# A change to a kernel

A Trainium2 kernel in raw Bass. Each change is traced through the code before it is run; then its result is given, and at the end why.

## The inputs

From the reference program:

~~~python
kernel_name = 'mk_decoder_preln_d4_seqx_r4_24ebf9'
~~~

The reference program's inputs, by name, type and shape:

~~~text
x: float32 [2, 1024, 256]
ctx_1024: float32 [2, 77, 256]
mask_BxS_ff1: float32 [2, 1024]
mask_BxS2_ik0: int32 [2, 77]
L0_attn_w_q: float32 [256, 256]
L0_attn_w_k: float32 [256, 256]
L0_attn_w_v: float32 [256, 256]
L0_attn_w_o: float32 [256, 256]
L0_xattn_Ws: float32 [256, 256]
L0_xattn_W: float32 [256, 256]
L0_xattn_w: float32 [256, 1]
L0_xattn_b: float32 [1, 256]
L0_xattn_Wcw: float32 [1, 256]
L0_xattn_bcw: float32 [1]
L0_xattn_Wcb: float32 [1, 256]
L0_xattn_bcb: float32 [1]
L0_ffn_Wr: float32 [256, 8]
L0_ffn_br: float32 [8]
L0_ffn_W1: float32 [8, 256, 512]
L0_ffn_b1: float32 [8, 512]
L0_ffn_W2: float32 [8, 512, 256]
L0_ffn_b2: float32 [8, 256]
L1_attn_Wk: float32 [256, 256]
L1_attn_bk: float32 [256]
L1_attn_Wq: float32 [256, 256]
L1_attn_bq: float32 [256]
L1_attn_Wv: float32 [256, 256]
L1_attn_bv: float32 [256]
L1_attn_Wp: float32 [256, 256]
L1_attn_bp: float32 [256]
L1_xattn_Wq: float32 [256, 256]
L1_xattn_Wk: float32 [256, 256]
L1_xattn_Wv: float32 [256, 256]
L1_xattn_Wcq: float32 [256, 256]
L1_xattn_Wck: float32 [256, 256]
L1_xattn_Wcv: float32 [256, 256]
L1_xattn_gamma: float32 [256]
L1_xattn_beta: float32 [256]
L1_xattn_W1: float32 [256, 256]
L1_xattn_b1: float32 [256]
L1_ffn_w1: float32 [1024, 256]
L1_ffn_b1: float32 [1024]
L1_ffn_w2: float32 [256, 1024]
L1_ffn_b2: float32 [256]
L2_attn_q_w: float32 [256, 256]
L2_attn_k_w: float32 [256, 256]
L2_attn_v_w: float32 [256, 256]
L2_attn_Wq: float32 [16, 16, 16]
L2_attn_Wk: float32 [16, 16, 16]
L2_attn_g_w: float32 [256, 256]
L2_attn_g_b: float32 [256]
L2_attn_base_decay_logits: float32 [16, 16]
L2_attn_out_w: float32 [256, 256]
L2_attn_out_b: float32 [256]
L2_attn_ln_g: float32 [256]
L2_attn_ln_b: float32 [256]
L2_xattn_Wq: float32 [256, 256]
L2_xattn_bq: float32 [256]
L2_xattn_Wk: float32 [256, 16]
L2_xattn_bk: float32 [16]
L2_xattn_Wv: float32 [256, 16]
L2_xattn_bv: float32 [16]
L2_xattn_Wo: float32 [256, 256]
L2_xattn_bo: float32 [256]
L2_ffn_W_in: float32 [2040, 256]
L2_ffn_b_in: float32 [2040]
L2_ffn_W_out: float32 [256, 2040]
L3_attn_Wq: float32 [256, 1024]
L3_attn_Wk: float32 [256, 1024]
L3_attn_Wv: float32 [256, 1024]
L3_attn_Wb: float32 [256, 8]
L3_attn_Wa: float32 [256, 8]
L3_attn_A_log: float32 [8]
L3_attn_dt_bias: float32 [8]
L3_attn_Wg: float32 [256, 1024]
L3_attn_o_norm_w: float32 [128]
L3_attn_Wo: float32 [1024, 256]
L3_attn_W_fc: float32 [256, 1024]
L3_attn_W_proj: float32 [1024, 256]
L3_xattn_Wqkv: float32 [256, 768]
L3_xattn_bqkv: float32 [768]
L3_xattn_Wqkv_aux: float32 [256, 768]
L3_xattn_bqkv_aux: float32 [768]
L3_xattn_Wo: float32 [256, 256]
L3_xattn_bo: float32 [256]
L3_xattn_g: float32 [16]
L3_ffn_router_w: float32 [8, 256]
L3_ffn_rg: float32 [8, 256, 1024]
L3_ffn_ru: float32 [8, 256, 1024]
L3_ffn_rd: float32 [8, 1024, 256]
L3_ffn_sg: float32 [256, 2048]
L3_ffn_su: float32 [256, 2048]
L3_ffn_sd: float32 [2048, 256]
~~~

## The kernel

This version passes the check below. Parts that the changes do not touch are left out, as marked.

~~~python
from contextlib import ExitStack
import numpy as np
import concourse.bass as bass
from concourse import mybir
P = 128
B = 2
S = 1024
N = B * S
NT = N // P
ST = S // P
D = 256
KC = D // P
S2 = 77
# ... lines 14 to 25 left out
    def sb(self, name, shape, dt=F32):
        return self.enter_context(self.nc.sbuf_tensor(f"{self.name}_{name}", shape, dt))
    def ps(self, name, shape, dt=F32):
# ... lines 29 to 43 left out
        def sb(name, shape, dt=F32):
            return ctx.enter_context(nc.sbuf_tensor(name, shape, dt))
# ... lines 46 to 72 left out
def norm_transpose(c, name, src, dst_tok=None, dst_T=None, eps=1e-5, gamma=None, beta=None, rms=False, ahead=()):
    nc = c.nc
    PAIRS = NT // 2
    with Stage(nc, name) as st:
# ... lines 77 to 80 left out
        shift = st.sb("shift", [P, NT])
        rows = dst_tok if dst_tok is not None else st.sb("rows", [P, NT, D])
        gb = st.sb("gb", [P, 2, 1, D])
        tp = st.ps("tp", [P, 4, 512])
        s = {n: st.sem(n) for n in ("ahead_in", "affine_in", "var", "std", "shaped", "scaled", "ready", "turned", "copied")}
        affine = gamma is not None
        with nc.Block() as block:
# ... lines 88 to 95 left out
            def _(dve):
# ... lines 97 to 102 left out
                if rms:
                    dve.tensor_tensor(shift[:], mv[:, :, 0], mv[:, :, 0], ALU.mult)
                    dve.drain()
                    dve.tensor_tensor(mv[:, :, 1], mv[:, :, 1], shift[:], ALU.add)
# ... lines 107 to 111 left out
                dve.scalar_tensor_tensor(out=shift[:], in0=mv[:, :, 0], scalar=0.0 if rms else -1.0, in1=rstd[:],
# ... lines 113 to 116 left out
                for pr in range(PAIRS + 2):
                    if pr < PAIRS:
                        for t in (2 * pr, 2 * pr + 1):
                            last = dve.tensor_scalar(rows[:, t, :], src[:, t, :], rstd[:, t:t + 1], shift[:, t:t + 1], ALU.mult, ALU.add)
# ... lines 121 to 133 left out
            if dst_T is not None:
                @block.tensor
                def _(pe):
                    for pr in range(PAIRS):
                        pe.wait_ge(s["ready"], pr + 1)
                        if pr >= 4:
                            pe.wait_ge(s["copied"], pr - 3)
                        for k in range(KC):
                            for j in range(2):
                                last = pe.transpose(tp[:, pr % 4, (2 * k + j) * P:(2 * k + j + 1) * P],
# ... lines 144 to 146 left out
            def _(act):
                act.wait_ge(s["var"], 1)
                act.activation(std[:], std[:], ACT.Sqrt).then_inc(s["std"], 1)
                if dst_T is not None:
                    for pr in range(PAIRS):
                        act.wait_ge(s["turned"], pr + 1)
                        act.activation(dst_T[:, :, 2 * pr * P:2 * (pr + 1) * P], tp[:, pr % 4, :].rearrange("p (k n) -> p k n", k=KC),
                                       ACT.Copy).then_inc(s["copied"], 1)
def project_add(c, name, src, w, bias=None):
    nc = c.nc
    PAIRS = NT // 2
    with Stage(nc, name) as st:
# ... lines 159 to 161 left out
        tp = st.ps("tp", [P, 2, 512])
        out = st.ps("out", [P, 4, 512])
        s = {n: st.sem(n) for n in ("w_in", "turned", "rowT", "mult", "added")}
# ... lines 165 to 167 left out
        with nc.Block() as block:
# ... lines 169 to 173 left out
            def _(pe):
                for pr in range(PAIRS + 1):
                    if pr < PAIRS:
                        if pr >= 2:
                            pe.wait_ge(s["rowT"], pr - 1)
                        for k in range(KC):
                            for j in range(2):
                                last = pe.transpose(tp[:, pr % 2, (2 * k + j) * P:(2 * k + j + 1) * P],
# ... lines 182 to 196 left out
            def _(act):
                for pr in range(PAIRS):
# ... lines 199 to 201 left out
                    act.activation(rowT[:, pr % 2].rearrange("p k j n -> p (k j n)"), tp[:, pr % 2, :], ACT.Copy).then_inc(s["rowT"], 1)
# ... lines 203 to 221 left out
def self_attention(c, name, wqk, wv, ao, causal_after, rope, bias, bv=None):
# ... lines 223 to 228 left out
    with Stage(nc, name) as st:
# ... lines 230 to 253 left out
        ps = st.ps("ps", [P, 8, 512])
        names = ("w_in", "c_in", "x_ready", "init", "proj", "rot", "sum", "v_mm", "v_ready",
                 "mx_mm", "mx_done", "nm", "p1", "rest", "p2", "p3", "qm", "stack", "stacked", "sc", "ex", "dg", "pv", "oT_ready", "o_T", "o_done", "pv_used")
# ... lines 257 to 273 left out
        with nc.Block() as block:
# ... lines 275 to 325 left out
            def _(pe):
                pe.wait_ge(s["init"], 1)
                with pe.Fori(0, B) as bi:
                    with pe.Fori(0, NC4) as ci:
# ... lines 330 to 407 left out
                        def weigh(n):
                            qh, kt = n // (2 * ST), n // 2 % ST
                            pe.wait_ge(s["ex"], it * NU2 + (n + 2))
                            if sums_alone(n):
                                pe.sem_inc(s["pv"], 2)
# ... lines 413 to 435 left out
                            last.then_inc(s["pv"], 2)
# ... lines 437 to 467 left out
            def _(act):
                with act.Fori(0, B * NC4) as it:
# ... lines 470 to 484 left out
                    for n in range(NU2):
# ... lines 486 to 489 left out
                        if n >= 4:
                            act.wait_ge(s["pv"], it * NU2 + (n - 3))
# ... lines 492 to 501 left out
            def _(dve):
# ... lines 503 to 505 left out
                with dve.Fori(0, B) as bi:
                    with dve.Fori(0, NC4) as ci:
# ... lines 508 to 556 left out
                        def finish(qh):
                            dve.wait_ge(s["pv"], it * NU2 + NU2 // LH * (qh + 1))
# ... lines 559 to 571 left out
                        for n in range(NU2):
# ... lines 573 to 578 left out
                            if causal_after and 0 <= j < 4:
                                dve.wait_ge(s["ex"], it * NU2 + (n + 1))
                                if n >= 4:
                                    dve.wait_ge(s["pv"], it * NU2 + (n - 3))
# ... lines 583 to 601 left out
        ps = st.ps("ps", [P, 8, 512])
        w_in, proj_a, proj_v, free_a, free_v = (st.sem(n) for n in ("w_in", "proj_a", "proj_v", "free_a", "free_v"))
# ... lines 604 to 620 left out
        bank = {"a": 0, "v": 4}
# ... lines 622 to 658 left out
    def sb(n, shape):
        return ctx.enter_context(c.nc.sbuf_tensor(f"{name}_{n}", shape, F32))
# ... lines 661 to 676 left out
        ps = st.ps("ps", [P, 8, 512])
# ... lines 678 to 720 left out
        ps = st.ps("ps", [P, 4, 512])
        w_sb = st.sb("w", [P, KC, M])
        b_sb = st.sb("b", [P, M])
        w_in, mult, out = st.sem("w_in"), st.sem("mult"), st.sem("out")
# ... lines 725 to 767 left out
def additive_attention(c, name, feat, feT, txb, sw, sb_rows):
# ... lines 769 to 771 left out
    with Stage(nc, name) as st:
# ... lines 773 to 789 left out
        names = ("w_in", "init", "tanh", "z", "row", "rho_read", "turned", "nmax", "exp", "sums", "gate", "added")
        s = {n: st.sem(n, primed=n in ("z", "row", "rho_read", "exp",)) for n in names}
# ... lines 792 to 794 left out
        with nc.Block() as block:
# ... lines 796 to 807 left out
            def _(act):
                act.wait_ge(s["w_in"], total)
                with act.Fori(0, B) as bi:
# ... lines 811 to 823 left out
                    last.then_inc(s["exp"], 1)
# ... lines 825 to 829 left out
            def _(dve):
# ... lines 831 to 836 left out
                with dve.Fori(0, B) as bi:
# ... lines 838 to 852 left out
                    dve.wait_ge(s["exp"], bi + 2)
# ... lines 854 to 870 left out
            def _(pe):
                pe.wait_ge(s["init"], 1)
                with pe.Fori(0, B) as bi:
# ... lines 874 to 881 left out
                    pe.wait_ge(s["exp"], bi + 1)
# ... lines 883 to 890 left out
        ps = st.ps("ps", [P, 2, 512])
        w_in, mult, out = st.sem("w_in"), st.sem("mult"), st.sem("out")
# ... lines 893 to 912 left out
def route(c, name, srcT, w, wgt, bias=None, top=1, slot=None):
    nc = c.nc
    with Stage(nc, name) as st:
# ... lines 916 to 928 left out
        before = st.sb("before", [P, NT, E])
# ... lines 930 to 932 left out
        names = ("w_in", "mult", "lT_ready", "turned", "shifted", "exp", "chosen", "counted", "rank_ready")
# ... lines 934 to 939 left out
        with nc.Block() as block:
# ... lines 941 to 970 left out
            def _(act):
                act.wait_ge(s["shifted"], 1)
                act.activation(p_[:], p_[:], ACT.Exp).then_inc(s["exp"], 1)
            @block.vector
            def _(dve):
# ... lines 976 to 1003 left out
                if top == 1:
                    dve.wait_ge(s["exp"], 1)
# ... lines 1006 to 1014 left out
                dve.wait_ge(s["exp"], 1)
# ... lines 1016 to 1055 left out
        ps = st.ps("ps", [P, 8, 512])
# ... lines 1057 to 1172 left out
        ps = st.ps("ps", [P, 8, 512])
# ... lines 1174 to 1341 left out
def add_expert_bias(c, name, wgt, b2):
    nc = c.nc
    with Stage(nc, name) as st:
# ... lines 1345 to 1347 left out
        ps = st.ps("ps", [P, 4, 512])
        w_in, turned, copied, mult, added = (st.sem(n) for n in ("w_in", "turned", "copied", "mult", "added"))
        with nc.Block() as block:
# ... lines 1351 to 1355 left out
            def _(pe):
# ... lines 1357 to 1360 left out
                pe.wait_ge(copied, 1)
# ... lines 1362 to 1366 left out
            def _(act):
                act.wait_ge(turned, 1)
                act.activation(wT[:].rearrange("e (n q) -> e n q", n=4), tps[0:E, :, :], ACT.Copy).then_inc(copied, 1)
# ... lines 1370 to 1374 left out
def softplus_attention(c, name, qT, kT, v, out):
# ... lines 1376 to 1378 left out
    with Stage(nc, name) as st:
        la = st.sb("la", [P, R, 512])
        wt = st.sb("wt", [P, R, 512])
        ps = st.ps("ps", [P, R, 512])
        po = st.ps("po", [P, 2, 2, 512])
        s = {n: st.sem(n) for n in ("score", "abs", "log", "w", "pv", "read")}
# ... lines 1385 to 1388 left out
        with nc.Block() as block:
            @block.tensor
            def _(pe):
                def scores(u):
# ... lines 1393 to 1398 left out
                    last.then_inc(s["score"], 1)
                def weigh(u):
                    b, qb, j = units[u]
                    o = order.index((b, qb))
                    if j == 0 and o >= 2:
                        pe.wait_ge(s["read"], o - 1)
# ... lines 1405 to 1409 left out
                    last.then_inc(s["pv"], 1)
# ... lines 1411 to 1416 left out
            def _(act):
                for u in range(len(units)):
                    act.wait_ge(s["score"], u + 1)
# ... lines 1420 to 1428 left out
            def _(dve):
                def copy_out(o):
                    b, qb = order[o]
                    dve.wait_ge(s["pv"], blocks[(b, qb)][-1] + 1)
                    dve.tensor_copy(out[:, b * ST + 4 * qb:b * ST + 4 * qb + 4, :].rearrange("p (g t) d -> p g (t d)", g=2),
                                    po[:, o % 2, :, :]).then_inc(s["read"], 1)
                for u, (b, qb, j) in enumerate(units):
                    dve.wait_ge(s["abs"], u + 1)
                    if u >= R:
                        dve.wait_ge(s["pv"], u - R + 1)
# ... lines 1439 to 1453 left out
def softmax_attention(c, name, qT, kT, v, out, resid, causal):
    nc = c.nc
    with Stage(nc, name) as st:
# ... lines 1457 to 1461 left out
        ps = st.ps("ps", [P, 2, 2, 512])
        pTp = st.ps("pTp", [P, 2, 512])
        po = st.ps("po", [P, 2, 512])
        s = {n: st.sem(n) for n in ("mask", "score", "nmax", "exp", "turned", "copied", "pv", "out")}
# ... lines 1466 to 1468 left out
        with nc.Block() as block:
# ... lines 1470 to 1476 left out
            def _(pe):
                def scores(t):
                    k0, nk = keys(t)
                    if t >= 2:
                        pe.wait_ge(s["exp"], t - 1)
# ... lines 1482 to 1486 left out
                    last.then_inc(s["score"], 1)
                def turn(t):
                    k0, nk = keys(t)
                    pe.wait_ge(s["exp"], t + 1)
                    if t >= 1:
                        pe.wait_ge(s["copied"], t)
# ... lines 1493 to 1497 left out
                def weigh(t):
                    k0, nk = keys(t)
                    nj = (nk + P - 1) // P
                    pe.wait_ge(s["copied"], t + 1)
# ... lines 1502 to 1507 left out
                    last.then_inc(s["pv"], 1)
# ... lines 1509 to 1516 left out
            def _(act):
                def exponent(t):
# ... lines 1519 to 1522 left out
                    act.activation(p_[:, t % 2, 0:nk], ps[:, t % 2].rearrange("p g n -> p (g n)")[:, 0:nk], ACT.Exp, scale=D ** -0.5,
                                   bias=nm[:, t % 2, 1:2], accum_out=total[:, t % 3, 0:1]).then_inc(s["exp"], 1)
                def copy(t):
                    k0, nk = keys(t)
                    act.wait_ge(s["turned"], t + 1)
                    if t >= 2:
                        act.wait_ge(s["pv"], t - 1)
                    rows = min(nk, P)
                    cols = (nk + P - 1) // P * P
                    act.activation(pT[0:rows, t % 2, 0:cols], pTp[:].rearrange("p g n -> p (g n)")[0:rows, 0:cols],
                                   ACT.Copy).then_inc(s["copied"], 1)
# ... lines 1534 to 1539 left out
            def _(dve):
                dve.wait_ge(s["mask"], 1)
                def top(t):
                    k0, nk = keys(t)
                    dve.wait_ge(s["score"], t + 1)
# ... lines 1545 to 1552 left out
                def finish(t):
                    dve.wait_ge(s["exp"], t + 1)
                    dve.reciprocal(total[:, t % 3, 1:2], total[:, t % 3, 0:1])
                    dve.drain()
                    dve.wait_ge(s["pv"], t + 1)
# ... lines 1558 to 1588 left out
        ps = st.ps("ps", [P, 8])
        w_in, summed, total = st.sem("w_in"), st.sem("summed"), st.sem("total")
# ... lines 1591 to 1613 left out
def quantized_ffn(c, name, r, w1q, s1, w2q, s2, b1, b2):
# ... lines 1615 to 1617 left out
    with Stage(nc, name) as st:
# ... lines 1619 to 1629 left out
        tp = st.ps("tp", [P, 2, 1024], BF16)
        ps = st.ps("ps", [P, 2, 2, 512])
# ... lines 1632 to 1639 left out
        with nc.Block() as block:
# ... lines 1641 to 1701 left out
            def _(pe):
                for q_s, t_s, qT_s, m_s, h_s, nk, wide in ((s["q"], s["turned"], s["qT"], s["mult"], s["h"], KC, True),
                                                           (s["q2"], s["turned2"], s["qT2"], s["mult2"], s["added"], FC, False)):
                    for t in range(NT + 1):
                        if t < NT:
# ... lines 1707 to 1709 left out
                            for k in range(nk):
                                last = pe.transpose(tp[:, t % 2, k * P:(k + 1) * P], q[:, t % 2, k * P:(k + 1) * P], idb[:])
# ... lines 1712 to 1724 left out
            def _(act):
                def copy(t, turned, mult, qT_s, width):
# ... lines 1727 to 1729 left out
                    act.activation(qT[:, t % 2, 0:width], tp[:, t % 2, 0:width], ACT.Copy).then_inc(qT_s, 1)
# ... lines 1731 to 1748 left out
        ps = st.ps("ps", [P, 2, 4, 512])
        w_in, mult_q, mult_k, out_q, out_k = (st.sem(n) for n in ("w_in", "mult_q", "mult_k", "out_q", "out_k"))
# ... lines 1751 to 1789 left out
        s = {n: st.sem(n, primed=n in ("kv", "y_out", "qM", "gathered",)) for n in names}
        U = KC * DH
        with nc.Block() as block:
            @block.sync
            def _(sp):
                load_weights(sp, [(dl[:], decay_logits), (sg[:, 0], spread), (sg[:, 1], gather)], s["w_in"])
                sp.wait_ge(s["w_in"], 48)
            @block.tensor
            def _(pe):
                pe.wait_ge(s["w_in"], 48)
                with pe.Fori(0, B) as bi:
                    def copies(u):
                        k, d = u // DH, u % DH
                        pe.wait_ge(s["kv"], bi * U + u if u >= 2 else bi * U + 1)
                        for h in range(2):
                            last = pe.matmul(vb[:, u % 2, h, :], sg[:, 0, d, :], vT[:, k, bass.ds(bi * S + h * 512, 512)],
                                             start=True, stop=True)
                        last.then_inc(s["spread"], 1)
                    def sums(u):
                        k, d = u // DH, u % DH
                        if d == 0:
                            pe.wait_ge(s["y_out"], bi * KC + 1)
                        pe.wait_ge(s["qM"], bi * U + (u + 2))
                        for h in range(2):
                            last = pe.matmul(y[:, k, h, :], sg[:, 1, d, :], qM[:, u % 2, h * 512:(h + 1) * 512],
                                             start=(d == 0), stop=(d == DH - 1))
                        last.then_inc(s["gathered"], 1)
                    for u in range(U + 2):
                        if u < U:
                            copies(u)
                        if u >= 2:
                            sums(u - 2)
            @block.vector
            def _(dve):
                dve.wait_ge(s["decay"], 1)
                with dve.Fori(0, B) as bi:
                    for u in range(U):
                        k, d = u // DH, u % DH
                        dve.wait_ge(s["spread"], bi * U + (u + 1))
                        dve.tensor_tensor(kv[:, u % 2, :].rearrange("p (h n) -> p h n", h=2),
                                          kT[:, k, bass.ds(bi * S, S)].rearrange("p (h n) -> p h n", h=2), vb[:, u % 2], ALU.mult).then_inc(s["kv"], 1)
                        dve.drain()
                        dve.wait_ge(s["qM"], bi * U + u if u >= 2 else bi * U + 1)
                        dve.tensor_tensor_scan(M[:, u % 2, :], dl[:, k:k + 1].broadcast_to([P, S]), kv[:, u % 2, :], 0.0,
                                               ALU.mult, ALU.add).then_inc(s["M"], 1)
            @block.gpsimd
            def _(pool):
                with pool.Fori(0, B) as bi:
                    for u in range(U):
                        k = u // DH
                        pool.wait_ge(s["q"], bi + 1)
                        pool.wait_ge(s["M"], bi * U + (u + 1))
                        pool.wait_ge(s["gathered"], bi * U + u if u >= 2 else bi * U + 1)
                        pool.tensor_tensor(qM[:, u % 2, :], M[:, u % 2, :], qb[:, k, :], ALU.mult).then_inc(s["qM"], 1)
            @block.scalar
            def _(act):
                act.wait_ge(s["w_in"], 48)
                act.activation(dl[:], dl[:], ACT.Sigmoid).then_inc(s["decay"], 1)
                with act.Fori(0, B) as bi:
                    act.activation(qb[:], qT[:, :, bass.ds(bi * S, S)], ACT.Copy).then_inc(s["q"], 1)
                    for k in range(KC):
                        act.wait_ge(s["gathered"], bi * U + ((k + 1) * DH + 1))
                        act.activation(vT[:, k, bass.ds(bi * S, S)].rearrange("p (h n) -> p h n", h=2), y[:, k], ACT.Copy).then_inc(s["y_out"], 1)
CROSS_CHUNKS = 5
VS = DH + 1
def cross_chunk_heads(ch):
    return ch * P // S2, min((ch * P + P - 1) // S2, P // DH - 1)
def cross_heads(c, name, qT, kT, v, out, clip=None):
    nc = c.nc
    HK = P // DH
    HG = HK // 2
    W = HK * S2
    WP = CROSS_CHUNKS * P
    VW = 3 * VS
    with Stage(nc, name) as st:
        hm = st.sb("hm", [P, HG])
        kb = st.sb("kb", [P, KC, B, HG, S2])
        vb = st.sb("vb", [P, KC, CROSS_CHUNKS, B, VW])
        sc = st.sb("sc", [P, 2, HK, S2])
        ex = st.sb("ex", [P, 2, WP])
# ... lines 1870 to 1879 stand in the diff
        pieces = []
        for h in range(H):
            k, hd = h // HK, h % HK
            for ch in range(CROSS_CHUNKS):
                a, z = max(hd * S2, ch * P), min((hd + 1) * S2, ch * P + P)
                if a < z:
                    col = (hd - cross_chunk_heads(ch)[0]) * VS
                    pieces.append((vb[a - ch * P:z - ch * P, k, ch, :, col:col + DH],
                                   v[a - hd * S2:z - hd * S2, :, h * DH:(h + 1) * DH]))
        V_IN = 16 * len(pieces)
        with nc.Block() as block:
            @block.sync
            def _(sp):
                sp.dma_start(hm[:], c.dram["head_mask"][:, 0:HG]).then_inc(s["w_in"], 16)
                sp.dma_start(vb[:].rearrange("p k c b n -> p (k c b n)"), c.dram["cross_ones"]).then_inc(s["v_zero"], 16)
                sp.wait_ge(s["v_zero"], 16)
                for dst, src in pieces:
                    sp.dma_start(dst, src).then_inc(s["v_in"], 16)
                sp.wait_ge(s["w_in"], 16)
# ... lines 1899 to 1904 stand in the diff
                        pool.wait_ge(s["mx"], u + 1)
                        m = mx[:, u % 2, :].rearrange("p (h a) -> p h a", a=1).broadcast_to([P, HK, S2])
                        pool.tensor_tensor(sc[:, u % 2], sc[:, u % 2], m, ALU.subtract).then_inc(s["shift"], 1)
# ... lines 1908 to 1917 stand in the diff
                                         kb[rows, k, t // ST].rearrange("p h n -> p (h n)"), start=True, stop=True)
                    last.then_inc(s["score"], 1)
                def turn(u):
                    pe.wait_ge(s["exp"], u + 1)
                    if u >= 1:
                        pe.wait_ge(s["copied"], u)
                    for ch in range(CROSS_CHUNKS):
                        last = pe.transpose(tp[:, ch // 4, (ch % 4) * P:(ch % 4 + 1) * P], ex[:, u % 2, ch * P:(ch + 1) * P], c.ident[:])
                    last.then_inc(s["turned"], 1)
                def weigh(u):
                    t, k = units[u]
                    if u == 0:
                        pe.wait_ge(s["v_in"], V_IN)
                    pe.wait_ge(s["copied"], u + 1)
                    if t >= 2 and k == 0:
                        pe.wait_ge(s["out"], t - 1)
                    for ch in range(CROSS_CHUNKS):
                        h0, h1 = cross_chunk_heads(ch)
                        a, z = (k * HK + h0) * VS, (k * HK + h1 + 1) * VS
                        last = pe.matmul(po[:, t % 2, a:z], eT[:, u % 2, ch * P:(ch + 1) * P], vb[:, k, ch, t // ST, 0:z - a],
                                         start=(k == 0 and ch == 0), stop=(ch == CROSS_CHUNKS - 1), skip_group_check=True)
                    last.then_inc(s["pv"], 1)
                for u in range(U + 2):
                    if u < U:
                        scores(u)
                    if 1 <= u <= U:
                        turn(u - 1)
                    if u >= 2:
                        weigh(u - 2)
            @block.scalar
            def _(act):
                act.wait_ge(s["padded"], 1)
                def copy(u):
                    act.wait_ge(s["turned"], u + 1)
                    if u >= 2:
                        act.wait_ge(s["pv"], u - 1)
                    act.activation(eT[:, u % 2, :], tp[:].rearrange("p a n -> p (a n)")[:, 0:WP], ACT.Copy).then_inc(s["copied"], 1)
                for u in range(U + 1):
                    if u < U:
                        act.wait_ge(s["shift"], u + 1)
                        if u >= 2:
                            act.wait_ge(s["turned"], u - 1)
                        act.activation(ex[:, u % 2, 0:W], sc[:, u % 2].rearrange("p h n -> p (h n)"), ACT.Exp,
                                       scale=DH ** -0.5).then_inc(s["exp"], 1)
                    if u >= 1:
                        copy(u - 1)
            @block.vector
            def _(dve):
                dve.wait_ge(s["w_in"], 16)
                for k in range(KC):
                    for b in range(B):
                        keys = kT[:, k:k + 1, b * S2:(b + 1) * S2].broadcast_to([P, HG, S2])
                        mask = hm[:].rearrange("p (h a) -> p h a", a=1).broadcast_to([P, HG, S2])
                        dve.tensor_tensor(kb[:, k, b], keys, mask, ALU.mult)
                dve.drain()
                dve.sem_inc(s["kb"], 1)
                def top(u):
                    dve.wait_ge(s["score"], u + 1)
                    if u >= 2:
                        dve.wait_ge(s["exp"], u - 1)
                    o, src = sc[:, u % 2].rearrange("p (g h) n -> p g (h n)", g=2), ps[:, u % 2, :, 0:HG * S2]
                    m4 = mx[:, u % 2, :].rearrange("p (g h) -> p g h", g=2)
                    if clip is not None:
                        dve.tensor_scalar(o, src, clip, -clip, ALU.min, ALU.max).then_inc(s["read"], 1)
                        dve.drain()
                        dve.tensor_reduce(mx[:, u % 2, :], sc[:, u % 2], AX.X, ALU.max).then_inc(s["mx"], 1)
                        return
                    src = src.rearrange("p g (h n) -> p g h n", h=HG)
                    dve.tensor_reduce(m4, src, AX.X, ALU.max)
                    dve.drain()
                    for g in range(2):
                        m = mx[:, u % 2, g * HG:(g + 1) * HG].rearrange("p (h a) -> p h a", a=1).broadcast_to([P, HG, S2])
                        last = dve.tensor_tensor(sc[:, u % 2, g * HG:(g + 1) * HG, :], src[:, g], m, ALU.subtract)
                    last.then_inc(s["shift"], 1)
                def finish(t):
                    dve.wait_ge(s["pv"], KC * (t + 1))
                    o = po[:, t % 2, 0:H * VS].rearrange("p (h d) -> p h d", h=H)
                    dve.reciprocal(sm[:, t % 2, :], o[:, :, DH])
                    dve.drain()
                    r = sm[:, t % 2, :].rearrange("p (h a) -> p h a", a=1).broadcast_to([P, H, DH])
                    dve.tensor_tensor(out[:, t, :].rearrange("p (h d) -> p h d", h=H), o[:, :, 0:DH], r, ALU.mult).then_inc(s["out"], 1)
                for u in range(U + 2):
                    if u < U:
                        top(u)
                    if u >= 2 and u % 2 == 1:
                        finish((u - 3) // 2)
TREE_DEPTH, TREES = 7, 8
def tree_ffn(c, name, srcT, wi, bi_sb, wo):
    nc = c.nc
    DEPTH, PAR = TREE_DEPTH, TREES
    W, WC = bi_sb.shape[1], wo.shape[1]
    Q = W // 4
    with Stage(nc, name) as st:
        l = st.sb("l", [P, 2, W])
        go = st.sb("go", [P, 2, W])
        on = st.sb("on", [P, 2, W])
        act_ = st.sb("act", [P, 2, WC * P])
        aT = st.sb("aT", [P, 2, 4, P])
        xt = st.sb("xt", [P, 2, KC, P])
        ps = st.ps("ps", [P, 4, 512])
        tp = st.ps("tp", [P, 2, 512])
        po = st.ps("po", [P, 2, 512])
        names = ("x", "init", "logit", "l", "silu", "path", "masked", "turned", "aT", "out", "added")
        s = {n: st.sem(n, primed=n in ("l", "aT", "added", "logit", "turned", "out", "silu", "masked",)) for n in names}
        GT = WC // 4
        with nc.Block() as block:
            LAST = NT // 2 - 1
            def n(i, k, q):
                return i * (2 * k) + q
            @block.tensor
            def _(pe):
# ... lines 2029 to 2036 left out
                def turn(i, j, g):
# ... lines 2038 to 2041 left out
                    for m in range(4):
                        last = pe.transpose(tp[:, q % 2, m * P:(m + 1) * P], act_[:, j, (4 * g + m) * P:(4 * g + m + 1) * P], c.ident[:])
# ... lines 2044 to 2091 left out
            def _(act):
# ... lines 2093 to 2096 left out
                def copies(i, j, groups):
                    for q in range(j * GT + groups[0], j * GT + groups[1]):
                        act.wait_ge(s["turned"], n(i, GT, q + 2))
                        act.wait_ge(s["out"], n(i, GT, max(q, 1)))
                        act.activation(aT[:, q % 2].rearrange("p m n -> p (m n)"), tp[:, q % 2, :], ACT.Copy).then_inc(s["aT"], 1)
# ... lines 2102 to 2159 left out
        ps = st.ps("ps", [P, 4, 512])
# ... lines 2161 to 2201 left out
def delta_project(c, name, head, w_sb, coef, hc, qkvg, bgk, kT, qT, qgT):
    nc = c.nc
    with Stage(nc, name) as st:
# ... lines 2205 to 2209 left out
        ps = st.ps("ps", [P, 4, 512])
        tp = st.ps("tp", [P, 4, 512])
        s = {n: st.sem(n) for n in ("proj", "silu", "ss", "sd", "k", "q", "hc", "turned", "copied", "qg")}
        with nc.Block() as block:
# ... lines 2214 to 2220 left out
            def _(pe):
# ... lines 2222 to 2227 left out
                for i, (kind, g) in enumerate(turns):
                    if g % 2 == 0:
                        pe.wait_ge(s[kind], g // 2 + 1)
                    if i >= 4:
                        pe.wait_ge(s["copied"], i - 3)
                    a = DK if kind == "k" else 0
                    for m in range(4):
                        last = pe.transpose(tp[:, i % 4, m * P:(m + 1) * P], qkvg[:, 4 * g + m, a:a + DK], c.ident[:])
                    last.then_inc(s["turned"], 1)
            @block.scalar
            def _(act):
# ... lines 2239 to 2247 left out
                for i, (kind, g) in enumerate(turns):
                    act.wait_ge(s["turned"], i + 1)
                    dst = {"k": kT, "q": qT, "qg": qgT}[kind]
                    act.activation(dst[:, 4 * g:4 * g + 4, :].rearrange("p t d -> p (t d)"), tp[:, i % 4, :],
                                   ACT.Copy).then_inc(s["copied"], 1)
# ... lines 2253 to 2299 left out
        ps = st.ps("ps", [P, 2, 3, 512])
        s = {n: st.sem(n) for n in ("w_in", "gs", "mm", "act", "dve", "lm")}
# ... lines 2302 to 2456 left out
        Sst = st.sb("S", [P, 2, B, DK])
# ... lines 2458 to 2461 left out
        s = {n: st.sem(n) for n in ("S", "ws", "dl", "kd", "o", "o_out")}
# ... lines 2463 to 2509 left out
def delta_output(c, name, w_sb, qkvg, o, og, oT, xi):
    nc = c.nc
    GN = NT // 4
    with Stage(nc, name) as st:
        sq = st.sb("sq", [P, NT, DK])
        ss = st.sb("ss", [P, NT])
        tp = st.ps("tp", [P, 4, 512])
        ps = st.ps("ps", [P, 4, 512])
        s = {n: st.sem(n) for n in ("ss", "sd", "o", "turned", "oT", "mult", "added")}
        with nc.Block() as block:
# ... lines 2520 to 2539 left out
            def _(act):
                def copy(g):
                    act.wait_ge(s["turned"], g + 1)
                    act.activation(oT[:, 4 * g:4 * g + 4, :].rearrange("p t d -> p (t d)"), tp[:, g, :], ACT.Copy).then_inc(s["oT"], 1)
# ... lines 2544 to 2548 left out
            def _(pe):
                for g in range(GN + 1):
                    if g < GN:
                        pe.wait_ge(s["o"], g + 1)
                        for m in range(4):
                            last = pe.transpose(tp[:, g, m * P:(m + 1) * P], og[:, 4 * g + m, :], c.ident[:])
# ... lines 2555 to 2624 left out
        h0, _ = cross_chunk_heads(ch)
# ... lines 2626 to 2941 left out
~~~

## The check

Each version is built for the chip and then run in the instruction-level simulator with its race detector on. The run must end, and the outputs must be finite and agree with the reference within bounds. A version can fail by a data race, a semaphore race, a deadlock, NaN or inf, wrong values, a read of memory that it has not written, or a refusal by the build. The simulator fills memory that was never written with NaN and refuses most reads of bytes that still belong to an earlier tile.

## Change 1, to the kernel above

~~~diff
--- before.py
+++ after.py
@@ -1870,10 +1870,11 @@
         mx = st.sb("mx", [P, 2, HK])
         sm = st.sb("sm", [P, 2, H])
         eT = st.sb("eT", [P, 2, WP])
+        idle = st.sb("idle", [P, 512], BF16)
         ps = st.ps("ps", [P, 2, 2, 512])
         tp = st.ps("tp", [P, 2, 512])
         po = st.ps("po", [P, 2, 512])
-        names = ("w_in", "v_zero", "v_in", "padded", "kb", "score", "read", "mx", "shift", "exp", "turned", "copied", "pv", "out")
+        names = ("w_in", "v_zero", "v_in", "idle", "padded", "kb", "score", "read", "mx", "shift", "exp", "turned", "copied", "pv", "out")
         s = {n: st.sem(n) for n in names}
         units = [(t, k) for t in range(NT) for k in range(KC)]
         U = len(units)
@@ -1899,6 +1900,7 @@
                 sp.wait_ge(s["v_in"], V_IN)
             @block.gpsimd
             def _(pool):
+                pool.memset(idle[:], 1.0).then_inc(s["idle"], 1)
                 pool.memset(ex[:, :, W:WP], 0.0).then_inc(s["padded"], 1)
                 if clip is not None:
                     for u in range(U):
@@ -1908,10 +1910,15 @@
             @block.tensor
             def _(pe):
                 pe.wait_ge(s["kb"], 1)
+                pe.wait_ge(s["idle"], 1)
+                def keep_going(u):
+                    for _ in range(6):
+                        pe.matmul(ps[:, u % 2, 0, HG * S2:512], idle[:, 0:P], idle[:, HG * S2:512], start=True, stop=True)
                 def scores(u):
                     t, k = units[u]
                     if u >= 2:
                         pe.wait_ge(s["shift"] if clip is None else s["read"], u - 1)
+                    keep_going(u)
                     for g in range(2):
                         rows = slice(g * P // 2, (g + 1) * P // 2)
                         last = pe.matmul(ps[:, u % 2, g, 0:HG * S2], qT[rows, k, t * P:(t + 1) * P],
~~~

### Trace

1. The diff, in order.
 - It adds `idle`, SBUF [P, 512] BF16, 1,024 bytes per partition, and a semaphore name "idle" in `names`.
 - GpSimd: `pool.memset(idle[:], 1.0).then_inc(s["idle"], 1)`, before the `ex` padding memset.
 - PE: `pe.wait_ge(s["idle"], 1)`, and `keep_going(u)`, six matmuls into `ps[:, u % 2, 0, HG * S2:512]`.
 - `scores(u)` calls `keep_going(u)` after its wait and before its own matmuls.

2. Sizes. The line defining DH is left out, but `W = HK * S2` must fit in WP = 640 while five chunks are filled. As HK divides 128, HK = 8, HG = 4, W = 616 and HG * S2 = 308. The new output is columns 308 to 511 of one bank, 204 fp32 columns. `idle[:, HG * S2:512]` is also 204 columns, and `idle[:, 0:P]` is 128 by 128. The output is [128, 204], which matches, stays in one 2 KiB bank and starts at byte 1,232, a multiple of 4. The moving slice starts at byte 616, a multiple of 2.

3. Are the operands legal? Both inputs are bf16 in SBUF and the output is an fp32 PSUM tile. Each matmul is its own group, `start=True, stop=True`, so nothing accumulates in low precision. GpSimd writes only SBUF. `BF16` is already a name in the file (`tp = st.ps("tp", [P, 2, 1024], BF16)`). PSUM was ps 4 banks + tp 2 + po 2 = 8, and no PSUM tile is added. SBUF grows by 1 KiB; the total cannot be formed from the printed lines.

4. Who writes `idle` before its first read? The memset covers all 512 columns on all partitions, and its increment is attached to it. PE waits for 1 before any unit, so all 12 matmuls of u = 0 and 1, and later ones, read written bytes. The semaphore has one incrementer and one waiter, and the value 1 can be met only by that memset. GpSimd needs nothing from PE to reach its first instruction, so no cycle arises. Its second memset still raises "padded", which ScalarE awaits.

5. Does `start=True` in the dummy matmul destroy scores that VectorE has yet to read? The Trainium skill's PSUM page says that `first_mm` clears written bits over the whole bank, not data, so columns 0 to 307 keep their values. The real score matmul that follows also has `start=True` and overwrites. No group spanning several matmuls lives in ps; po, whose groups stay open across chunks, is in other banks. Bits left set on columns 308 to 511 feed no accumulation.

6. Can the dummy write collide with a VectorE read of the same bank? Columns differ, but a collision goes by bank and quadrant, so order is needed.
 - u = 0, 1: the two ps slots are fresh; no read of either precedes.
 - u = 2: slot 0. With no clip, the wait is shift >= 1, raised by `last.then_inc(s["shift"], 1)` in `top(0)`, on the final of the two subtractions that read ps; the reduction and the g = 0 subtraction precede it on VectorE, a strict FIFO engine. With clip, "read" >= 1 is raised by the sole PSUM read of `top(0)`.
 - u = 17: slot 1, wait for 16, raised by `top(15)`, slot 1.
 - u = 31 (NT 16, KC 2, U 32): slot 1, wait for 30, raised by `top(29)`.
 `keep_going(u)` is placed after this wait. Meanwhile `top(u - 1)` may be reading the other slot, in other banks.

7. Can VectorE start `top(u)` while a dummy of u is still writing? "score" is on the last real matmul, behind the dummies in queue order, and the skill's TensorE page says that MATMULs start and complete in program order. So `score >= u + 1` implies that the six are done.

8. Do the dummies clash with neighbours on PE? They use all 128 rows; score g = 0 uses rows 0 to 63 in the same bank, and g = 1 uses bank 1. The skill warns of two writes from different row tiles of one tiling mode into one bank at once. The full-height dummy occupies the row groups that g = 0 needs, so these are not two concurrent disjoint row tiles, and the columns are disjoint too. The six dummies rewrite the same bytes on one queue in order, and nobody reads them.

9. Do columns 308 to 511 reach any output? `top` reads `ps[:, u % 2, :, 0:HG * S2]` only. The dummy values, 128.0, are finite and unread.

10. Weighing: no fault was met. The riskiest new access is the dummy write into bank `ps[:, u % 2, 0]` against VectorE's read of unit u - 2, closed by `pe.wait_ge(s["shift"] if clip is None else s["read"], u - 1)` standing before `keep_going(u)`. What remains open is the unseen SBUF total, with only 1 KiB added. The forecast is that the version passes.

Verdict before the run: it passes the check (chance of passing: 93 in 100).

### Result

The version passed the check. It also gave the right result on a Trainium2 chip.

## Why change 1 passed

A near version failed with a data race:

~~~text
PsumBankConflict: PSUM bank conflict (core 0): Activation READ(l2x_tp) and the earlier PE WRITE(l2x_tp) both use PSUM bank 5, partitions 0-31, and nothing orders them: the earlier instruction is PE instruction #5985 and engine Activation is only synchronized with PE instructions through #5979.
Prior Instruction I-13236 :  PE Matmult out=[dt.float32@l2x_tp_set+640:[[1024, 128], [1, 384]]] in=[dt.bfloat16@l2x_idle_set+128:[[512, 128], [1, 384]], dt.bfloat16@l2x_idle_set:[[512, 128], [1, 128]]] start_tensor_calc=True stop_tensor_calc=True tile_size=(128, 128) tile_position=(0, 0) 
[cut]
~~~

From that version to this one:

~~~diff
--- before.py
+++ after.py
@@ -1912,11 +1912,12 @@
                 pe.wait_ge(s["kb"], 1)
                 pe.wait_ge(s["idle"], 1)
-                def keep_going():
-                    for _ in range(4):
-                        pe.matmul(tp[:, 1, P:512], idle[:, 0:P], idle[:, P:512], start=True, stop=True)
+                def keep_going(u):
+                    for _ in range(6):
+                        pe.matmul(ps[:, u % 2, 0, HG * S2:512], idle[:, 0:P], idle[:, HG * S2:512], start=True, stop=True)
                 def scores(u):
                     t, k = units[u]
                     if u >= 2:
                         pe.wait_ge(s["shift"] if clip is None else s["read"], u - 1)
+                    keep_going(u)
                     for g in range(2):
                         rows = slice(g * P // 2, (g + 1) * P // 2)
@@ -1948,5 +1949,4 @@
                         scores(u)
                     if 1 <= u <= U:
-                        keep_going()
                         turn(u - 1)
                     if u >= 2:
~~~

The place most likely to break is the dummy write into bank `ps[:, u % 2, 0]`, which VectorE reads for unit u - 2. The line that keeps it right is `pe.wait_ge(s["shift"] if clip is None else s["read"], u - 1)`, which stands before `keep_going(u)`. It proves that the PSUM reads of `top(u - 2)`, the last reader of that slot, are done. On the other side, `score` is raised by the real matmul behind the dummies. The PE completes matmuls in order, so `dve.wait_ge(s["score"], u + 1)` covers them too.

The near version wrote `tp[:, 1, P:512]` just before `turn(u - 1)`. The wait that frees `tp`, `pe.wait_ge(s["copied"], u)`, is inside `turn`, after the dummies. So from the second call on, ScalarE could still be in `copy`, reading all of `tp` up to WP. The message names that pair: Activation READ and PE WRITE of `l2x_tp` in PSUM bank 5, with Activation synchronized only through PE #5979 and the write at #5985.

The dummy columns differ from those `copy` reads in that bank, but the deciding rule, in the message and on the PSUM skill page, is that two engines must be ordered per bank and quadrant, whatever the columns.

The trace in hindsight. Step 6 decided it, with step 7 closing the other direction. Its counts hold: u = 2 waits for 1, u = 17 for 16, u = 31 for 30, each raised by the `top` of the same slot. Step 2 rested on a left-out DH and inferred HG * S2 = 308; the near message does not show that shape, but the ordering argument does not need it. The U = 32 in step 6 follows from NT = 16 and KC = 2. The result settles the doubt about the unseen SBUF total, since the build accepted the extra 1 KiB. Step 8's row-tile concern is also met by the correct result on the chip, for this run.

To carry over. When filler matmuls are added to a PSUM bank that another engine reads, check that they stand after the wait that frees that bank and before the matmul whose increment releases the reader, even where their columns are never read.
